# A change to a kernel

A Trainium2 kernel in raw Bass. Each change is traced through the code before it is run; then its result is given, and at the end why.

## The inputs

From the reference program:

~~~python
kernel_name = 'mk_recurrent_d1_jaxref_r8_1e2448'
~~~

The reference program's inputs, by name, type and shape:

~~~text
L0_attn_hidden_states: float32 [2, 512, 512]
L0_attn_in_proj_w: float32 [18560, 512]
L0_attn_conv_w: float32 [10240, 1, 4]
L0_attn_conv_b: float32 [10240]
L0_attn_dt_bias: float32 [128]
L0_attn_D: float32 [128]
L0_attn_norm_w: float32 [8192]
L0_attn_out_proj_w: float32 [512, 8192]
L0_ffn_w1: int32 [5504, 64]
L0_ffn_s1: float32 [11008]
L0_ffn_w2: int32 [5504, 64]
L0_ffn_s2: float32 [11008]
L0_ffn_w3: int32 [5504, 64]
L0_ffn_s3: float32 [11008]
~~~

## The kernel

This version passes the check below. Parts that the changes do not touch are left out, as marked.

~~~python
from contextlib import ExitStack
import concourse.bass as bass
from concourse import mybir
ALU = mybir.AluOpType
ACT = mybir.ActivationFunctionType
F32 = mybir.dt.float32
R32 = mybir.dt.float32r
I32 = mybir.dt.int32
P = 128
SEQS, SEQ, DIM = 2, 512, 512
KT = DIM // P
HEADS, HD = 128, 64
GROUPS, CHUNK = 8, 128
INTER = HEADS * HD
GCH = INTER // GROUPS
HALF = GCH // 2
GH = HEADS // GROUPS
NC = SEQ // CHUNK
TT = SEQS * SEQ // P
CONVS = GCH // P + 2
TILES = GCH // P
BODIES = SEQS * GROUPS
NQ = 4
Q_DT, Q_DEC, Q_CS, Q_CD = range(NQ)
EPS = 1e-5
DT_MIN, DT_MAX = 0.001, 100.0
HIDDEN = 1376
MT = HIDDEN // P
MREST = HIDDEN - MT * P
SH = 4
Q_BUFS = (2, 1, 1)
LN_TILES = [(0, 2), (2, 4), (4, 8)]
X_POS = [0, 2, 4, 5, 6, 7, 8, 9]
BC_POS = [1, 3]
class Body:
    def __init__(self, n, seq, group):
        self.n, self.seq, self.group = n, seq, group
    def plus(self, d):
        m = self.seq + d
        if m == self.seq:
            return self
        return Body(self.n + d, m % SEQS, self.group + m // SEQS if m // SEQS else self.group)
    def exists(self):
        return not isinstance(self.n, int) or 0 <= self.n < BODIES
    def is_number(self, n):
        return isinstance(self.n, int) and self.n == n
def at(body, k, d):
    k += d
    return body.plus(k // TILES), k % TILES
def wait(eng, sem, count):
    if isinstance(count, int) and count <= 0:
        return
    eng.wait_ge(sem, count)
FILL, DRAIN = Body(-1, 1, -1), Body(BODIES, 0, GROUPS)
def over_bodies(eng, step, ahead=None, drain=None):
    for n in range(BODIES):
        for k in range(TILES):
            step(Body(n, n % SEQS, n // SEQS), k)
            if n == BODIES - 1 and ahead:
                ahead(k)
    for k in range(3):
        if drain:
            drain(k)
        step(DRAIN, k)
def group_exists(group):
    return not isinstance(group, int) or 0 <= group < GROUPS
def gate_piece(body, k):
    if body.seq == 1 and k >= 2:
        group, pos = body.group + 1, k - 2
    elif body.seq == 0 and k < 2:
        group, pos = body.group, k + 6
    else:
        return []
    return [(group, pos)] if group_exists(group) else []
def out_piece(body, k):
    return [(body.group, k)] if body.seq == 0 and body.exists() else []
def bc_piece(body, k):
    nx = body.plus(1)
    return [(nx, k // 2 - 1)] if k in (2, 4) and nx.exists() else []
def split_mm(pe, dst, terms):
    for i, (a_hi, a_lo, b_hi, b_lo) in enumerate(terms):
        pe.matmul(dst, a_hi, b_hi, start=(i == 0), stop=False)
        pe.matmul(dst, a_hi, b_lo, start=False, stop=False)
        mm = pe.matmul(dst, a_lo, b_hi, start=False, stop=(i == len(terms) - 1))
    return mm
def by_head(ap):
    return ap.rearrange("p (c j d) -> p c j d", j=2, d=HD)
def per_token(hp, q, k, chunks):
    return (hp[:, q, k, :].rearrange("p (j c) -> p c j", j=2)[:, 0:chunks, :].unsqueeze(3)
            .broadcast_to((P, chunks, 2, HD)))
def build(nc, x, w_conv, w_gate, w_out, w_dt, conv_p, norm_p, head_p, consts, w1q, w1s, w3q, w3s,
          w2q, w2s, shifts, out):
    x_t = x.rearrange("b (t p) d -> (b t) p d", p=P)
    out_t = out.rearrange("b (t p) d -> (b t) p d", p=P)
    cs_d = nc.dram_tensor("cs_d", (SEQS, HEADS, SEQ), F32).ap()
    e_d = nc.dram_tensor("e_d", (SEQS, HEADS, SEQ), F32).ap()
    hp_d = nc.dram_tensor("hp_d", (SEQS, P, NQ, GROUPS, TILES, 2 * NC), F32).ap()
    mamba_d = nc.dram_tensor("mamba_d", (TT, P, DIM), F32).ap()
    with ExitStack() as ctx:
        def sem(name):
            return ctx.enter_context(nc.semaphore(name))
        def alloc(stack, name, shape, dt=F32):
            return stack.enter_context(nc.sbuf_tensor(name, [P] + shape, dt))
        sh = alloc(ctx, "sh", [2, SH], I32)
        rstd = alloc(ctx, "rstd", [NC])
        rstd_sum = alloc(ctx, "rstd_sum", [NC])
        neg_half = alloc(ctx, "neg_half", [8])
        one = alloc(ctx, "one", [1])
        nw_all = alloc(ctx, "nw_all", [GROUPS, TILES])
        dc_all = alloc(ctx, "dc_all", [GROUPS, TILES])
        cw_all = alloc(ctx, "cw_all", [GROUPS, CONVS, 5])
        alloc(ctx, "to_line", [40])
        ident = alloc(ctx, "ident", [P])
        mask = alloc(ctx, "mask", [P])
        xn_hi = alloc(ctx, "xn_hi", [KT, SEQS * SEQ], R32)
        xn_lo = alloc(ctx, "xn_lo", [KT, SEQS * SEQ], R32)
        main = ExitStack()
        conv_hi = [alloc(main, f"conv_hi{i}", [KT, P], R32) for i in range(3)]
        conv_lo = [alloc(main, f"conv_lo{i}", [KT, P], R32) for i in range(3)]
        raw_x = alloc(main, "raw_x", [2, DIM])
        raw_b = alloc(main, "raw_b", [DIM])
        raw_g = alloc(main, "raw_g", [DIM])
        raw_o = alloc(main, "raw_o", [DIM])
        z = alloc(main, "z", [3, SEQ])
        b_t = alloc(main, "b_t", [SEQ])
        gate_hi = [alloc(main, f"gate_hi{h}", [KT, HALF], R32) for h in range(2)]
        gate_lo = [alloc(main, f"gate_lo{h}", [KT, HALF], R32) for h in range(2)]
        c_t = alloc(main, "c_t", [2, SEQ])
        xt = alloc(main, "xt", [4, SEQ])
        gm = alloc(main, "gm", [NC, CHUNK])
        b_tok = alloc(main, "b_tok", [NC, P])
        gate = alloc(main, "gate", [4, SEQ])
        lm = [alloc(main, f"lm{i}", [2 * NC, CHUNK]) for i in range(3)]
        hp = [alloc(main, f"hp{h}", [NQ, TILES, 2 * NC]) for h in range(2)]
        pre = ExitStack()
        x_in = alloc(pre, "x_in", [TT, DIM])
        stage = alloc(pre, "stage", [NQ, GROUPS, TILES, 2 * NC])
        wdt_raw = alloc(pre, "wdt_raw", [KT, P])
        wdt_hi = alloc(pre, "wdt_hi", [KT, P], R32)
        qt = [alloc(pre, f"qt{q}", [TT, CHUNK]) for q in range(NQ)]
        ecs = alloc(pre, "ecs", [TT, CHUNK])
        soft = alloc(pre, "soft", [TT, CHUNK])
        wdt_lo = alloc(pre, "wdt_lo", [KT, P], R32)
        heads = alloc(pre, "heads", [3])
        d_row = alloc(pre, "d_row", [P])
        pick = alloc(pre, "pick", [2, P // 2])
        bn = alloc(pre, "bn", [TT, 6])
        mv = alloc(pre, "mv", [TT, 2])
        ln_r = alloc(pre, "ln_r", [TT])
        ones = alloc(pre, "ones", [CHUNK])
        pre.close()
        wout_hi, wout_lo = [], []
        for h in range(2):
            wout_hi.append(alloc(main, f"wout_hi{h}", [4, DIM], R32))
            wout_lo.append(alloc(main, f"wout_lo{h}", [4, DIM], R32))
            if h == 0:
                acc = alloc(main, "acc", [TT, DIM])
        sq = alloc(main, "sq", [SEQ])
        sq_sum = alloc(main, "sq_sum", [SEQ])
        y_hi = alloc(main, "y_hi", [2, SEQ], R32)
        y_lo = alloc(main, "y_lo", [2, SEQ], R32)
        yt = alloc(main, "yt", [2, SEQ])
        ec = [alloc(main, f"ec{i}", [(NC - 1) * CHUNK]) for i in range(2)]
        xdt = alloc(main, "xdt", [NC * P])
        xw = alloc(main, "xw", [(NC - 1) * P])
        state = alloc(main, "state", [NC - 1, P])
        main.close()
        q_raw = [[alloc(ctx, f"q_raw{i}{k}", [DIM], I32) for k in range(Q_BUFS[i])] for i in range(3)]
        q_s = [[alloc(ctx, f"q_s{i}{k}", [DIM]) for k in range(Q_BUFS[i])] for i in range(3)]
        up_hi = [[alloc(ctx, f"up_hi{i}{k}", [KT, P], R32) for k in range(2)] for i in range(2)]
        up_lo = [[alloc(ctx, f"up_lo{i}{k}", [KT, P], R32) for k in range(2)] for i in range(2)]
        w2_hi = alloc(ctx, "w2_hi", [MT + 1, DIM], R32)
        w2_lo = alloc(ctx, "w2_lo", [MT + 1, DIM], R32)
        h_hi = alloc(ctx, "h_hi", [MT + 1, SEQS * SEQ], R32)
        h_lo = alloc(ctx, "h_lo", [MT + 1, SEQS * SEQ], R32)
        fa = alloc(ctx, "fa", [2, DIM])
        fh = alloc(ctx, "fh", [2, DIM])
        bank = [ctx.enter_context(nc.psum_tensor(f"bank{i}", [P, 512], F32)) for i in range(8)]
        ps_a, ps_g, ps_x, ps_y = bank[0:4]
        ps_o = bank[4:8]
        qt_bank = bank[4:8]
        x_in_s = [sem(f"x_in_s{i}") for i in range(TT)]
        ident_in = sem("ident_in")
        small_in = sem("small_in")
        wdt_in = sem("wdt_in")
        bn_done = sem("bn_done")
        lnr_done = sem("lnr_done")
        xn_done = sem("xn_done")
        xnt_done = sem("xnt_done")
        xnhi_done = sem("xnhi_done")
        xnlo_done = sem("xnlo_done")
        wdt_s = sem("wdt_s")
        wdtlo_s = sem("wdtlo_s")
        dtp_done = sem("dtp_done")
        pick_done = sem("pick_done")
        dmm_done = sem("dmm_done")
        dc_done = sem("dc_done")
        pa = sem("pa")
        pd = sem("pd")
        dt_done, wg_done = sem("dt_done"), sem("wg_done")
        qt_tr = sem("qt_tr")
        qt_ev = sem("qt_ev")
        cs_out = [sem(f"cs_out{b}") for b in range(SEQS)]
        e_out = [sem(f"e_out{b}") for b in range(SEQS)]
        hp0_ev = sem("hp0_ev")
        hp_out = sem("hp_out")
        init_p = sem("init_p")
        rawx_in = [sem(f"rawx_in{i}") for i in range(2)]
        rawb_in = sem("rawb_in")
        rawg_in = sem("rawg_in")
        gate0_in = [sem(f"gate0_in{i}") for i in range(4)]
        rawo_in = sem("rawo_in")
        hp_in = [sem(f"hp_in{i}") for i in range(2)]
        row_in = [sem(f"row_in{i}") for i in range(3)]
        ec_in = [sem(f"ec_in{i}") for i in range(2)]
        whi_x, whi_b, whi_g, whi_o = sem("whi_x"), sem("whi_b"), sem("whi_g"), sem("whi_o")
        ws_o = sem("ws_o")
        wlo_x, wlo_b, wlo_g, wlo_o = sem("wlo_x"), sem("wlo_b"), sem("wlo_g"), sem("wlo_o")
        xp_done, bp_done = sem("xp_done"), sem("bp_done")
        tap0_x, tap0_b = sem("tap0_x"), sem("tap0_b")
        taps_x, taps_b = sem("taps_x"), sem("taps_b")
        xs_done, bs_done = sem("xs_done"), sem("bs_done")
        gate_done = sem("gate_done")
        gev_done = sem("gev_done")
        gs_done = sem("gs_done")
        gm_mm, gm_done = sem("gm_mm"), sem("gm_done")
        bt_mm, bt_done = sem("bt_mm"), sem("bt_done")
        ss_mm, rs_done, rv_done = sem("ss_mm"), sem("rs_done"), sem("rv_done")
        tx_done = sem("tx_done")
        xdt_done, xw_done = sem("xdt_done"), sem("xw_done")
        min_done, exp_done, sc_done = sem("min_done"), sem("exp_done"), sem("sc_done")
        yd_done, yo_done = sem("yd_done"), sem("yo_done")
        st_mm, st0_done, st1_done, st_done = sem("st_mm"), sem("st0_done"), sem("st1_done"), sem("st_done")
        y1_done, t0_done, add_done, yg_done = sem("y1_done"), sem("t0_done"), sem("add_done"), sem("yg_done")
        hi_done, lo_done, sq_done, sqa_done = sem("hi_done"), sem("lo_done"), sem("sq_done"), sem("sqa_done")
        o_done = sem("o_done")
        zero_done = sem("zero_done")
        acc_done = sem("acc_done")
        mamba_out = sem("mamba_out")
        q_in = [[sem(f"q_in{i}{k}") for k in range(Q_BUFS[i])] for i in range(3)]
        sh_in = sem("sh_in")
        nib_done = [sem(f"nib_done{i}") for i in range(3)]
        val_done = [sem(f"val_done{i}") for i in range(3)]
        fhi_done = [sem(f"fhi_done{i}") for i in range(3)]
        flo_done = [sem(f"flo_done{i}") for i in range(3)]
        up_done = sem("up_done")
        fs_done = sem("fs_done")
        fm_done = sem("fm_done")
        hhi_done = sem("hhi_done")
        hlo_done = sem("hlo_done")
        dn_done = sem("dn_done")
        g_done = sem("g_done")
        r1_done = sem("r1_done")
        r2_done = sem("r2_done")
        s_in = [sem(f"s_in{i}") for i in range(2)]
        o_out = [sem(f"o_out{i}") for i in range(2)]
        def sums(body):
            return ps_x if body.is_number(BODIES - 1) else ps_g
        half = [slice(NC * b, NC * (b + 1)) for b in range(SEQS)]
        def token_steps(eng, b):
            eng.wait_ge(pa, (N_SOFT + N_EXPS) * b + N_SOFT)
            eng.wait_ge(pd, N_PD * b + 1)
            eng.tensor_tensor(qt[Q_DT][:, half[b], :], qt[Q_DT][:, half[b], :], ecs[:, half[b], :],
                              ALU.add).then_inc(dt_done, 1)
            eng.wait_ge(dt_done, 3 * b + 1)
            eng.tensor_scalar(qt[Q_DT][:, half[b], :], qt[Q_DT][:, half[b], :], DT_MIN, DT_MAX, ALU.max,
                              ALU.min).then_inc(dt_done, 1)
            eng.wait_ge(dt_done, 3 * b + 2)
            eng.tensor_scalar(qt[Q_CD][:, half[b], :], qt[Q_DT][:, half[b], :], heads[:, 2:3], None,
                              ALU.mult).then_inc(dt_done, 1)
        block = ctx.enter_context(nc.Block())
        N_SOFT = 3
        N_EXPS = NC + 1
        N_PD = 1 + NC
        def gate_raw_tile(group, pos):
            return [raw_g[:, :], raw_o[:, :], gate[:, 2, :], gate[:, 3, :]][pos] if group == 0 and pos < 4 else raw_g[:, :]
        def wait_gate_piece(eng, group, pos):
            if group == 0 and pos < 4:
                eng.wait_ge(gate0_in[pos], 16)
            else:
                eng.wait_ge(rawg_in, 16 * (8 * group + pos - 3))
        def z_bc(body, i):
            return xt[:, 3, :] if body.n == 0 and i == 1 else z[:, 2, :]
        def gate_bank(body, k):
            return ps_g if body.exists() else (ps_y if k == 6 else ps_x)
        def wait_hp(eng, body):
            if body.n == 0:
                eng.wait_ge(hp0_ev, NQ)
            else:
                eng.wait_ge(hp_in[body.seq], 16 * (body.group + body.seq))
        def store_out(sp, t):
            sp.wait_ge(r2_done, t + 1)
            h = col_parts(t)[0]
            sp.dma_start(out_t[t][:, h], fh[:, t % 2, h]).then_inc(o_out[t % 2], 16)
        @block.sync
        def _(sp):
            for t in range(NC):
                sp.dma_start(x_in[:, t, :], x_t[t]).then_inc(x_in_s[t], 16)
            def load_hp(body):
                wait(sp, st_done, TILES * (body.n - 1))
                sp.dma_start(hp[body.seq][:, :, :, :], hp_d[body.seq, :, :, body.group]).then_inc(hp_in[body.seq], 16)
            def load_rows(body, k):
                bd, kr = at(body, k, 3)
                if bd.exists():
                    m = TILES * bd.n + kr
                    if bd.n < SEQS and kr == 0:
                        sp.wait_ge(cs_out[bd.n], 16)
                    wait(sp, yd_done, m - 2)
                    sp.dma_start(lm[m % 3][:, :, :].rearrange("p (j c) l -> p j (c l)", j=2),
                                 cs_d[bd.seq, GH * bd.group + 2 * kr:GH * bd.group + 2 * kr + 2, :]
                                 .partition_broadcast(P)).then_inc(row_in[m % 3], 16)
            def step(body, k):
                for bd, i in bc_piece(body, k + 1):
                    wait(sp, wlo_b, 2 * bd.n + i)
                    sp.dma_start(raw_b[:, :], w_conv[bd.group, BC_POS[i]]).then_inc(rawb_in, 16)
                bx, kx = at(body, k, 5)
                if bx.exists():
                    if kx > 0:
                        wait(sp, wlo_x, TILES * bx.n + kx - 1)
                    sp.dma_start(raw_x[:, kx % 2, :], w_conv[bx.group, X_POS[kx]]).then_inc(rawx_in[kx % 2], 16)
                nx = body.plus(1)
                if k == 3 and nx.exists() and body.n > 0:
                    load_hp(nx)
                load_rows(body, k)
                bd, ke = at(body, k, 1)
                if bd.exists():
                    if bd.n < SEQS and ke == 0:
                        sp.wait_ge(e_out[bd.n], 16)
                    wait(sp, add_done, TILES * bd.n + ke - 1)
                    for j in range(2):
                        sp.dma_start(ec[ke % 2][HD * j:HD * j + HD, :],
                                     e_d[bd.seq, GH * bd.group + 2 * ke + j, CHUNK:SEQ].partition_broadcast(HD)
                                     ).then_inc(ec_in[ke % 2], 16)
                bd, k1 = at(body, k, 1)
                for group, pos in out_piece(bd, k1):
                    wait(sp, wlo_o, TILES * group + pos)
                    if group == 0 and pos == 0:
                        sp.wait_ge(wlo_g, 2)
                    sp.dma_start(raw_o[:, :], w_out[group, pos]).then_inc(rawo_in, 16)
                for group, pos in gate_piece(bd, k1):
                    wait(sp, wlo_g, 8 * group + pos)
                    sp.dma_start(raw_g[:, :], w_gate[group, pos]).then_inc(rawg_in, 16)
                if k == 4 and body.is_number(0):
                    sp.wait_ge(hp_out, 16 * SEQS)
                    load_hp(nx)
                if k == 4 and body.is_number(BODIES - 1):
                    sp.wait_ge(acc_done, NC * (BODIES - 1))
                    sp.dma_start(mamba_d[0:NC].rearrange("t p d -> p t d"), acc[:, 0:NC, :]).then_inc(mamba_out, 16)
            def load_x(kx):
                wait(sp, wlo_x, kx - 1)
                sp.dma_start(raw_x[:, kx % 2, :], w_conv[0, X_POS[kx]]).then_inc(rawx_in[kx % 2], 16)
            def load_gate(pos):
                if pos < 4:
                    sp.dma_start(gate_raw_tile(0, pos), w_gate[0, pos]).then_inc(gate0_in[pos], 16)
                else:
                    sp.wait_ge(wlo_g, 1 if pos == 4 else pos)
                    sp.dma_start(raw_g[:, :], w_gate[0, pos]).then_inc(rawg_in, 16)
            sp.dma_start(wdt_raw[:, :, :], w_dt).then_inc(wdt_in, 16)
            sp.dma_start(raw_b[:, :], w_conv[0, BC_POS[0]]).then_inc(rawb_in, 16)
            load_gate(0)
            load_x(0)
# ... lines 362 to 376 left out
            def load_up(m, k, m_rows, parts=(0, 1)):
                for i in parts:
                    wq, ws = ((w1q, w1s), (w3q, w3s))[i]
                    kb = k % Q_BUFS[i]
                    wait(sp, flo_done[i], m + 1 - Q_BUFS[i])
                    v = [up_cols(t, m_rows) for t in (q_raw[i][kb], q_s[i][kb])]
                    sp.dma_start(v[0], wq[:, :, bass.ds(m * P, m_rows)]).then_inc(q_in[i][kb], 16)
                    sp.dma_start(v[1], ws[:, :, bass.ds(m * P, m_rows)]).then_inc(q_in[i][kb], 16)
            def load_down(m, m_rows):
                wait(sp, flo_done[2], m)
                sp.dma_start(q_raw[2][0][0:m_rows, :], w2q[bass.ds(m * P, m_rows), :]).then_inc(q_in[2][0], 16)
                sp.dma_start(q_s[2][0][0:m_rows, :], w2s[bass.ds(m * P, m_rows), :]).then_inc(q_in[2][0], 16)
            def ahead(s):
                if s == 4:
                    sp.wait_ge(xp_done, TILES * BODIES)
                    load_up(0, 0, P)
                if s == 5:
                    load_up(1, 1, P, (0,))
                    load_down(0, P)
                if s == 7:
                    load_up(1, 1, P, (1,))
# ... lines 398 to 401 left out
            def load_q(m, k, rows):
                load_up(m, k, rows)
                load_down(m - 1, P)
# ... lines 405 to 420 left out
        def _(pe):
            def fp32_chunks(dst, lhs, rhs, chunks):
                for c in chunks:
                    mm = pe.matmul(dst[:, c * P:(c + 1) * P], lhs(c), rhs(c), start=True, stop=True)
                return mm
            def project_bc(bd, i):
                pe.wait_ge(wlo_b, 2 * bd.n + i + 1)
                t = slice(bd.seq * SEQ, (bd.seq + 1) * SEQ)
                split_mm(pe, ps_g[:, :], [
                    (conv_hi[2][:, q, :], conv_lo[2][:, q, :], xn_hi[:, q, t], xn_lo[:, q, t])
                    for q in range(KT)]).then_inc(bp_done, 1)
            def y_off(body, k):
                n = TILES * body.n + k
                pv, kp = at(body, k, -1)
                if pv.exists():
                    pe.wait_ge(st_done, n)
                    pe.wait_ge(y1_done, n)
                    fp32_chunks(ps_y, lambda c: state[:, c - 1, :], lambda c: c_t[:, pv.seq, c * P:(c + 1) * P],
                                range(1, NC)).then_inc(yo_done, 1)
            def conv(body, k):
                bd, kx = at(body, k, 3)
                if bd.exists():
                    m = TILES * bd.n + kx
                    pe.wait_ge(wlo_x, m + 1)
                    wait(pe, taps_x, 3 * m)
                    t = slice(bd.seq * SEQ, (bd.seq + 1) * SEQ)
                    split_mm(pe, ps_a[:, :], [
                        (conv_hi[kx % 2][:, q, :], conv_lo[kx % 2][:, q, :], xn_hi[:, q, t], xn_lo[:, q, t])
                        for q in range(KT)]).then_inc(xp_done, 1)
            def y_diag(body, k):
# ... lines 451 to 469 left out
            def gate_mm(body, k):
                nx = body.plus(1)
                bd, kg = at(body, k, 2)
                if bd.exists():
# ... lines 474 to 486 left out
                    split_mm(pe, gate_bank(body, k)[:, :], [
                        (gate_hi[kg // 4][:, q, o], gate_lo[kg // 4][:, q, o], xn_hi[:, q, t], xn_lo[:, q, t])
                        for q in range(KT)]).then_inc(gate_done, 1)
            def out_mm(body, k):
# ... lines 491 to 552 left out
            def turn_x(body, k):
                n = TILES * body.n + k
                bd, k1 = at(body, k, 1)
                if bd.exists():
                    pe.wait_ge(xs_done, TILES * bd.n + k1 + 1)
                    wait(pe, st_done, n + 1)
                    for c in range(NC):
                        mm = pe.transpose(ps_x[:, c * P:(c + 1) * P], xt[:, k1 % 4, c * P:(c + 1) * P], ident[:, :])
                    mm.then_inc(tx_done, 1)
# ... lines 562 to 592 left out
            def turn(t):
                pe.wait_ge(xn_done, t + 1)
                wait(pe, xnlo_done, t - 3)
                for k in range(KT):
                    mm = pe.transpose(bank[4 + t % 4][:, k * P:(k + 1) * P], x_in[:, t, k * P:(k + 1) * P], ident[:, :])
                mm.then_inc(xnt_done, 1)
            def steps_dt(b, dst):
                t = slice(b * SEQ, (b + 1) * SEQ)
                pe.wait_ge(xnhi_done, NC * (b + 1))
                for w in (wdt_hi, wdt_lo):
                    for k in range(KT):
                        pe.matmul(dst[:, :], w[:, k, :], xn_hi[:, k, t], start=(w is wdt_hi and k == 0), stop=False)
                pe.wait_ge(xnlo_done, NC * (b + 1))
                for k in range(KT):
                    mm = pe.matmul(dst[:, :], wdt_hi[:, k, :], xn_lo[:, k, t], start=False, stop=(k == KT - 1))
                mm.then_inc(dtp_done, 1)
            def turn_q(b):
                for q in range(NQ):
                    for c in range(NC):
                        mm = pe.transpose(qt_bank[q][:, c * P:(c + 1) * P], qt[q][:, NC * b + c, :], ident[:, :])
                    mm.then_inc(qt_tr, 1)
            def second_values():
                pe.wait_ge(wg_done, 4)
                pe.wait_ge(qt_ev, NQ)
                turn_q(1)
# ... lines 618 to 650 left out
            def up(m, k, rows, b, i, last=1):
                t = slice(b * SEQ, (b + 1) * SEQ)
                pe.wait_ge(flo_done[i], m + 1)
                wait(pe, fm_done, 2 * m - 2 + b)
                mm = split_mm(pe, bank[4 * k + 2 * b + i][0:rows, :], [
                    (up_hi[i][k][:, kk, 0:rows], up_lo[i][k][:, kk, 0:rows], xn_hi[:, kk, t], xn_lo[:, kk, t])
                    for kk in range(KT)])
                if i == last:
                    mm.then_inc(up_done, 1)
# ... lines 660 to 663 left out
            def tile(m, k, rows):
                for b in range(SEQS):
                    for i in range(2):
                        up(m, k, rows, b, i)
# ... lines 668 to 686 left out
        def _(act):
            def round_x(body, k):
                bd, kx = at(body, k, 4)
                if bd.exists():
                    m = TILES * bd.n + kx
                    act.wait_ge(rawx_in[kx % 2], 16 * (TILES // 2 * bd.n + kx // 2 + 1))
                    wait(act, xp_done, m - 1)
                    act.activation(conv_hi[kx % 2][:, :, :], raw_x[:, kx % 2, :].rearrange("p (k j) -> p k j", k=KT),
                                   ACT.Copy).then_inc(whi_x, 1)
            def raw_bc(body, k):
                nx = body.plus(1)
                if k in (4, 5) and nx.exists():
                    i = k - 4
                    act.wait_ge(bp_done, 2 * nx.n + i + 1)
                    if not nx.is_number(0):
                        wait(act, bs_done, 2 * nx.n + i)
                    pos = BC_POS[i]
                    act.activation(z_bc(nx, i), ps_g[:, :], ACT.Identity, scale=cw_all[:, nx.group, pos, 3:4],
                                   bias=cw_all[:, nx.group, pos, 4:5]).then_inc(tap0_b, 1)
            def round_bc(body, k):
                for bd, i in bc_piece(body, k):
                    act.wait_ge(rawb_in, 16 * (2 * bd.n + i + 1))
                    wait(act, bp_done, 2 * bd.n + i)
                    act.activation(conv_hi[2][:, :, :], raw_b[:, :].rearrange("p (k j) -> p k j", k=KT),
                                   ACT.Copy).then_inc(whi_b, 1)
            def round_gate(body, k):
                for group, pos in gate_piece(body, k):
                    wait_gate_piece(act, group, pos)
                    wait(act, gate_done, 2 * TILES * (group - 1) + TILES + (4 if pos < 4 else 8))
                    act.activation(gate_hi[pos // 4][:, pos % 4, :], raw_g[:, :], ACT.Copy).then_inc(whi_g, 1)
            def round_out(body, k):
                for group, pos in out_piece(body, k):
# ... lines 719 to 733 left out
            def weights(body, k):
                round_x(body, k)
                raw_bc(body, k)
                round_bc(body, k)
                round_gate(body, k)
                round_out(body, k)
            def work_a(body, k):
                bd, k1 = at(body, k, 1)
                if bd.exists():
                    m = TILES * bd.n + k1
                    if k1 == 0:
                        wait_hp(act, bd)
                    act.wait_ge(min_done, m + 1)
                    for u in range(2 * NC):
                        e = act.activation(lm[m % 3][:, u, :], lm[m % 3][:, u, :], ACT.Exp,
                                           bias=hp[bd.seq][:, Q_CS, k1, u:u + 1])
                    e.then_inc(exp_done, 1)
            def silu_gate(bd, kg):
                m = TILES * bd.n + kg
                act.wait_ge(gev_done, m + 1)
                act.activation(gate[:, kg % 4, :], gate[:, kg % 4, :], ACT.Silu).then_inc(gs_done, 1)
            def silu_x(bd, kx):
                m = TILES * bd.n + kx
                act.wait_ge(taps_x, 3 * m + 3)
                wait(act, y1_done, m - 3)
                act.activation(xt[:, kx % 4, :], z[:, kx % 2, :], ACT.Silu).then_inc(xs_done, 1)
            def gate_raw(body, k):
                bd, kg = at(body, k, 2)
                if bd.exists():
                    m = TILES * bd.n + kg
                    act.wait_ge(gate_done, m + 1)
                    wait(act, yg_done, m - 3)
                    act.activation(gate[:, kg % 4, :], gate_bank(body, k)[:, :], ACT.Copy).then_inc(gev_done, 1)
            def silu_bc(nx, i):
                act.wait_ge(taps_b, 3 * (2 * nx.n + i) + 3)
                if i == 0:
                    wait(act, bt_mm, nx.n)
                else:
                    wait(act, yo_done, TILES * (nx.n - 1))
                act.activation(b_t[:, :] if i == 0 else c_t[:, nx.seq, :], z_bc(nx, i), ACT.Silu
                               ).then_inc(bs_done, 1)
            def raw_x_conv(body, k):
                bd, kx = at(body, k, 3)
                if bd.exists():
                    m = TILES * bd.n + kx
                    pos = X_POS[kx]
                    act.wait_ge(xp_done, m + 1)
                    wait(act, xs_done, m - 1)
                    act.activation(z[:, kx % 2, :], ps_a[:, :], ACT.Identity, scale=cw_all[:, bd.group, pos, 3:4],
                                   bias=cw_all[:, bd.group, pos, 4:5]).then_inc(tap0_x, 1)
            def silus(body, k):
                nx = body.plus(1)
                for d in range(2):
                    bd, kg = at(body, k, d)
                    if bd.exists():
                        silu_gate(bd, kg)
                bd, kx = at(body, k, 2)
                if bd.exists():
                    silu_x(bd, kx)
                if k in (4, 6) and nx.exists():
                    silu_bc(nx, k // 2 - 2)
            def late_silu(body, k):
                bd, kx = at(body, k, 3)
                if bd.exists():
                    silu_x(bd, kx)
            def work_b(body, k):
                raw_x_conv(body, k)
                rest(body, k)
# ... lines 802 to 822 left out
            def step(body, k):
                work_a(body, k)
                weights(body, k)
                work_b(body, k)
            def round_xn(b):
                for t in range(NC * b, NC * b + NC):
                    act.wait_ge(xnt_done, t + 1)
                    act.activation(xn_hi[:, :, t * P:(t + 1) * P],
                                   bank[4 + t % 4][:, :].rearrange("p (k j) -> p k j", k=KT), ACT.Copy
                                   ).then_inc(xnhi_done, 1)
            def softplus(b, src):
                soft_exp(b, src)
                soft_ln(b)
            def soft_exp(b, src):
                n_pa = (N_SOFT + N_EXPS) * b
                if b == 0:
                    act.wait_ge(small_in, 16 * 4)
                act.wait_ge(dtp_done, b + 1)
                act.activation(qt[Q_DEC][:, half[b], :].rearrange("p c l -> p (c l)"), src[:, :],
                               ACT.Abs, bias=heads[:, 0:1]).then_inc(pa, 1)
                act.wait_ge(pa, n_pa + 1)
                act.activation(soft[:, half[b], :], qt[Q_DEC][:, half[b], :], ACT.Exp, scale=-1.0).then_inc(pa, 1)
            def soft_ln(b):
                act.wait_ge(pa, (N_SOFT + N_EXPS) * b + 2)
                act.activation(ecs[:, half[b], :], soft[:, half[b], :], ACT.Ln, bias=1.0).then_inc(pa, 1)
            def send_sums(b):
                act.wait_ge(pd, N_PD * (b + 1))
                act.dma_start(cs_d[b].rearrange("h (c l) -> h c l", c=NC), qt[Q_CS][:, half[b], :]).then_inc(cs_out[b], 16)
            def decays(b):
                act.activation(ecs[:, half[b], :], qt[Q_CS][:, half[b], :], ACT.Exp).then_inc(pa, 1)
                for c in range(NC * b, NC * b + NC):
                    act.activation(qt[Q_DEC][:, c, :], qt[Q_CS][:, c, :], ACT.Exp, bias=qt[Q_CS][:, c, CHUNK - 1:CHUNK],
                                   scale=-1.0).then_inc(pa, 1)
                act.wait_ge(pa, (N_SOFT + N_EXPS) * b + N_SOFT + 1)
                act.dma_start(e_d[b].rearrange("h (c l) -> h c l", c=NC), ecs[:, half[b], :]).then_inc(e_out[b], 16)
            def stage_hp(b):
                if b:
                    act.wait_ge(hp_out, 16 * b)
                for q in (Q_CS, Q_CD):
                    act.wait_ge(qt_tr, NQ * b + q + 1)
                    act.activation(stage[:, q, :, :, :].rearrange("p g k (j c) -> p c (g k) j", c=NC),
                                   qt_bank[q][:, :].rearrange("p (c u j) -> p c u j", c=NC, j=2),
                                   ACT.Copy, scale=-1.0 if q == Q_CS else 1.0).then_inc(qt_ev, 1)
            def first_hp():
                for q in range(NQ):
                    act.wait_ge(qt_tr, q + 1)
                    act.activation(hp[0][:, q, :, :].rearrange("p k (j c) -> p c k j", c=NC),
                                   qt_bank[q][:, :].rearrange("p (c g k j) -> p g c k j", c=NC, g=GROUPS, j=2)[:, 0],
                                   ACT.Copy, scale=-1.0 if q == Q_CS else 1.0).then_inc(hp0_ev, 1)
# ... lines 872 to 910 left out
            def send_hp(k):
                for b in range(SEQS):
                    if k == 2 * b + 1:
                        act.wait_ge(qt_ev, NQ * (b + 1))
                        act.dma_start(hp_d[b], stage[:, :, :, :, :]).then_inc(hp_out, 16)
# ... lines 916 to 938 left out
            def step(body, k):
                if body.n == 0 and k < 4:
                    first_steps(body, k)
                else:
                    work_a(body, k)
                    weights(body, k)
                    work_b(body, k)
            def unpack(m, k, h, rows, parts):
                for i in parts:
                    act.wait_ge(val_done[i], m + 1)
                    if i < 2:
                        wait(act, up_done, 2 * m - 2)
                        act.activation(up_hi[i][k][:, :, 0:rows],
                                       up_cols(q_s[i][k % Q_BUFS[i]], rows),
                                       ACT.Copy).then_inc(fhi_done[i], 1)
                    else:
                        act.activation(w2_hi[0:rows, m, :], q_s[i][0][0:rows, :], ACT.Copy).then_inc(fhi_done[i], 1)
            def ahead(s):
                if s == 5:
                    act.wait_ge(bs_done, 2 * BODIES)
                    act.wait_ge(wlo_g, 8 * GROUPS)
                    act.wait_ge(wlo_o, TILES * GROUPS)
                if s in (5, 6):
                    unpack(0, 0, 0, P, UP[s - 5:s - 4])
            def drain(k):
                if k == 1:
                    unpack(1, 1, 0, P, UP)
# ... lines 966 to 968 left out
            def silus_up(m, k, rows):
                for b in range(SEQS):
                    act.wait_ge(up_done, 2 * m + b + 1)
                    wait(act, fm_done, 2 * m + b - 1)
                    act.activation(fa[0:rows, b, :], bank[4 * k + 2 * b][0:rows, :], ACT.Silu).then_inc(fs_done, 1)
            def hidden(m, k, rows):
                for b in range(SEQS):
                    act.wait_ge(fm_done, 2 * m + b + 1)
                    act.activation(h_hi[0:rows, m, b * SEQ:(b + 1) * SEQ], fh[0:rows, b, :],
                                   ACT.Copy).then_inc(hhi_done, 1)
# ... lines 979 to 991 left out
            def taps(bd, pos, dst, src, ready, done, i):
                dve.wait_ge(ready, i + 1)
                for d in range(1, 4):
                    if d > 1:
                        dve.wait_ge(done, 3 * i + d - 1)
                    dve.scalar_tensor_tensor(dst[:, d:SEQ], src[:, 0:SEQ - d], cw_all[:, bd.group, pos, 3 - d:4 - d],
                                             dst[:, d:SEQ], ALU.mult, ALU.add).then_inc(done, 1)
            def mask_gm(body, k):
                n = TILES * body.n + k
                nx = body.plus(1)
                if k == 7 and nx.exists():
                    dve.wait_ge(gm_mm, nx.n + 1)
                    wait(dve, sc_done, n + 1)
                    dve.tensor_tensor(gm[:, :, :], ps_g[:, :].rearrange("p (c l) -> p c l", c=NC),
                                      mask[:, :].unsqueeze(1).broadcast_to((P, NC, CHUNK)), ALU.mult
                                      ).then_inc(gm_done, 1)
            def smallest(body, k):
                bd, kr = at(body, k, 2)
                if bd.exists():
                    m = TILES * bd.n + kr
                    if kr == 0:
                        wait_hp(dve, bd)
                    dve.wait_ge(row_in[m % 3], 16 * (m // 3 + 1))
                    dve.scalar_tensor_tensor(lm[m % 3][:, :, :],
                                             hp[bd.seq][:, Q_CS, kr, :].unsqueeze(2).broadcast_to((P, 2 * NC, CHUNK)),
                                             -1.0, lm[m % 3][:, :, :], ALU.mult, ALU.min).then_inc(min_done, 1)
            def scores(body, k):
                bd, k1 = at(body, k, 1)
                if bd.exists():
                    m = TILES * bd.n + k1
                    dve.wait_ge(exp_done, m + 1)
                    if k1 == 0:
                        dve.wait_ge(gm_done, bd.n + 1)
                    lm_c = lm[m % 3][:, :, :].rearrange("p (j c) l -> p j (c l)", j=2)
                    dve.scalar_tensor_tensor(lm_c, lm_c, 1.0, gm[:, :, :].rearrange("p c l -> p (c l)").unsqueeze(1)
                                             .broadcast_to((P, 2, SEQ)), ALU.mult, ALU.mult).then_inc(sc_done, 1)
# ... lines 1028 to 1108 left out
            def moments(g):
                for t in range(*LN_TILES[g]):
                    dve.wait_ge(x_in_s[t], 16)
                    dve.bn_stats(bn[:, t, :], x_in[:, t, :]).then_inc(bn_done, 1)
            def combine(g):
                first, end = LN_TILES[g]
                for t in range(first, end):
                    dve.wait_ge(bn_done, first + t + 1)
                    dve.bn_aggr(mv[:, t, :], bn[:, t, :]).then_inc(bn_done, 1)
            def norm(g):
                dve.wait_ge(lnr_done, 2 * g + 2)
                for t in range(*LN_TILES[g]):
                    dve.tensor_scalar(x_in[:, t, :], x_in[:, t, :], mv[:, t, 0:1], ln_r[:, t:t + 1], ALU.subtract,
                                      ALU.mult).then_inc(xn_done, 1)
            def low_xn(b):
                for t in range(NC * b, NC * b + NC):
                    dve.wait_ge(xnhi_done, t + 1)
                    o = slice(t * P, (t + 1) * P)
                    dve.tensor_tensor(xn_lo[:, :, o], bank[4 + t % 4][:, :].rearrange("p (k j) -> p k j", k=KT),
                                      xn_hi[:, :, o].bitcast(F32), ALU.subtract).then_inc(xnlo_done, 1)
            def relu_dt(b, src):
                dve.wait_ge(pa, (N_SOFT + N_EXPS) * b + 1)
                dve.tensor_scalar(qt[Q_DT][:, half[b], :].rearrange("p c l -> p (c l)"), src[:, :],
                                  heads[:, 0:1], 0.0, ALU.add, ALU.max).then_inc(pd, 1)
            def cumulate(b):
                dve.wait_ge(dt_done, 3 * (b + 1))
                for c in range(NC * b, NC * b + NC):
                    dve.tensor_tensor_scan(qt[Q_CS][:, c, :], ones[:, :], qt[Q_CD][:, c, :], 0.0, ALU.mult,
                                           ALU.add).then_inc(pd, 1)
            def stage_hp(b):
                if b:
                    dve.wait_ge(hp_out, 16 * b)
                for q in (Q_DT, Q_DEC):
                    dve.wait_ge(qt_tr, NQ * b + q + 1)
                    if b == 0:
                        dve.wait_ge(hp0_ev, q + 1)
                    dve.tensor_copy(stage[:, q, :, :, :].rearrange("p g k (j c) -> p c (g k) j", c=NC),
                                    qt_bank[q][:, :].rearrange("p (c u j) -> p c u j", c=NC, j=2)).then_inc(qt_ev, 1)
# ... lines 1147 to 1204 left out
            def ahead(s):
                if s in (5, 6):
                    unpack(0, 0, 0, P, UP[s - 5:s - 4])
            def drain(k):
                if k == 1:
                    unpack(1, 1, 0, P, UP)
            over_bodies(dve, step, ahead, drain=drain)
            unpack(0, 0, 0, P, DOWN)
            def hidden(m, k, rows):
                for b in range(SEQS):
                    dve.wait_ge(fs_done, 2 * m + b + 1)
                    wait(dve, hlo_done, 2 * m + b - 1)
                    dve.tensor_tensor(fh[0:rows, b, :], bank[4 * k + 2 * b + 1][0:rows, :], fa[0:rows, b, :],
                                      ALU.mult).then_inc(fm_done, 1)
# ... lines 1219 to 1228 left out
        def _(pool):
            pool.memset(neg_half[:, :], -0.5).then_inc(init_p, 1)
            pool.memset(one[:, :], 1.0).then_inc(init_p, 1)
            def deviation(g):
                t = slice(*LN_TILES[g])
                pool.wait_ge(bn_done, 2 * LN_TILES[g][1])
                pool.tensor_scalar(ln_r[:, t], mv[:, t, 1], EPS, None, ALU.add).then_inc(lnr_done, 1)
                if g == 0:
                    pool.wait_ge(init_p, 1)
                pool.wait_ge(lnr_done, 2 * g + 1)
                pool.tensor_tensor(ln_r[:, t], ln_r[:, t], neg_half[:, t], ALU.pow).then_inc(lnr_done, 1)
            def weigh(b):
                pool.wait_ge(pa, (N_SOFT + N_EXPS) * (b + 1))
                pool.wait_ge(pd, N_PD * (b + 1))
                pool.tensor_tensor(qt[Q_DEC][:, half[b], :], qt[Q_DEC][:, half[b], :], qt[Q_DT][:, half[b], :],
                                   ALU.mult).then_inc(wg_done, 1)
                pool.tensor_copy(qt[Q_CD][:, half[b], :],
                                 ecs[:, half[b], CHUNK - 1:CHUNK].broadcast_to((P, NC, CHUNK))).then_inc(wg_done, 1)
            def low_x(kx):
                pool.wait_ge(whi_x, kx + 1)
                pool.tensor_tensor(conv_lo[kx % 2][:, :, :], raw_x[:, kx % 2, :].rearrange("p (k j) -> p k j", k=KT),
                                   conv_hi[kx % 2][:, :, :].bitcast(F32), ALU.subtract).then_inc(wlo_x, 1)
            def low_bc(i):
                pool.wait_ge(whi_b, i + 1)
                pool.tensor_tensor(conv_lo[2][:, :, :], raw_b[:, :].rearrange("p (k j) -> p k j", k=KT),
                                   conv_hi[2][:, :, :].bitcast(F32), ALU.subtract).then_inc(wlo_b, 1)
            def split_gate(pos):
                wait_gate_piece(pool, 0, pos)
                pool.tensor_copy(gate_hi[pos // 4][:, pos % 4, :], gate_raw_tile(0, pos)).then_inc(whi_g, 1)
                pool.wait_ge(whi_g, pos + 1)
                pool.tensor_tensor(gate_lo[pos // 4][:, pos % 4, :], gate_raw_tile(0, pos),
                                   gate_hi[pos // 4][:, pos % 4, :].bitcast(F32), ALU.subtract).then_inc(wlo_g, 1)
            def low_y(body, k):
                n = TILES * body.n + k
                kp = at(body, k, -1)[1]
                pool.wait_ge(hi_done, n)
                wait(pool, o_done, n - 2)
                pool.tensor_tensor(y_lo[:, kp % 2, :], yt[:, kp % 2, :], y_hi[:, kp % 2, :].bitcast(F32),
                                   ALU.subtract).then_inc(lo_done, 1)
            def step(body, k):
# ... lines 1269 to 1285 left out
                if bd.exists():
                    pool.wait_ge(whi_x, TILES * bd.n + kx + 1)
                    pool.tensor_tensor(conv_lo[kx % 2][:, :, :],
                                       raw_x[:, kx % 2, :].rearrange("p (k j) -> p k j", k=KT),
                                       conv_hi[kx % 2][:, :, :].bitcast(F32), ALU.subtract).then_inc(wlo_x, 1)
                if n == 2:
                    weigh(1)
                for bd, i in bc_piece(body, k):
                    pool.wait_ge(whi_b, 2 * bd.n + i + 1)
                    pool.tensor_tensor(conv_lo[2][:, :, :], raw_b[:, :].rearrange("p (k j) -> p k j", k=KT),
                                       conv_hi[2][:, :, :].bitcast(F32), ALU.subtract).then_inc(wlo_b, 1)
                if n == 1:
                    pool.wait_ge(pd, SEQS * N_PD)
                for group, pos in gate_piece(body, k):
                    pool.wait_ge(whi_g, 8 * group + pos + 1)
                    pool.tensor_tensor(gate_lo[pos // 4][:, pos % 4, :], raw_g[:, :],
                                       gate_hi[pos // 4][:, pos % 4, :].bitcast(F32), ALU.subtract).then_inc(wlo_g, 1)
                for group, pos in out_piece(body, k):
                    pool.wait_ge(whi_o, TILES * group + pos + 1)
# ... lines 1305 to 1336 left out
            def unpack(m, k, h, rows, parts):
                for i in parts:
                    pool.wait_ge(fhi_done[i], m + 1)
                    if i < 2:
                        pool.tensor_tensor(up_lo[i][k][:, :, 0:rows], up_cols(q_s[i][k % Q_BUFS[i]], rows), up_hi[i][k][:, :, 0:rows].bitcast(F32),
                                           ALU.subtract).then_inc(flo_done[i], 1)
                    else:
                        pool.tensor_tensor(w2_lo[0:rows, m, :], q_s[i][0][0:rows, :], w2_hi[0:rows, m, :].bitcast(F32),
                                           ALU.subtract).then_inc(flo_done[i], 1)
            def ahead(s):
                if s in (5, 6):
                    unpack(0, 0, 0, P, UP[s - 5:s - 4])
            def drain(k):
                if k == 2:
                    unpack(1, 1, 0, P, UP)
# ... lines 1352 to 1354 left out
            def hidden(m, k, rows):
                for b in range(SEQS):
                    t = slice(b * SEQ, (b + 1) * SEQ)
                    pool.wait_ge(hhi_done, 2 * m + b + 1)
                    pool.tensor_tensor(h_lo[0:rows, m, t], fh[0:rows, b, :], h_hi[0:rows, m, t].bitcast(F32),
                                       ALU.subtract).then_inc(hlo_done, 1)
            staggered(pool, unpack, hidden)
def up_cols(t, rows):
    return t[:, :].rearrange("p (k j) -> p k j", k=KT)[:, :, 0:rows]
def over_tiles(eng, tile, first=1):
    if first == 1:
        tile(1, 1, P)
    with eng.Fori(1, MT // 2) as i:
        for k in range(2):
            tile(i * 2 + k, k, P)
    tile(MT, MT % 2, MREST)
def col_parts(t):
    return [slice(0, DIM // 2), slice(DIM // 2, DIM)] if t == TT - 1 else [slice(0, DIM)]
UP, DOWN = (0, 1), (2,)
# ... lines 1374 to 1393 left out
def kernel(**inputs):
# ... lines 1395 to 1404 left out
    def conv_order(x, b, c, axis):
        parts = np.split(x, 8, axis)
        return np.concatenate([parts[0], b, parts[1], c] + parts[2:], axis)
    w_conv = conv_order(x_w, b_w, c_w, 2).reshape(KT, P, GROUPS, CONVS, P).transpose(2, 3, 1, 0, 4)
    w_gate = g_w.reshape(KT, P, GROUPS, 2, HALF).transpose(2, 3, 0, 1, 4)
    w_out = a["attn_out_proj_w"].T.reshape(GROUPS, 8, P, DIM)
    w_dt = wt[:, 2 * INTER + 2 * GROUPS * P:].reshape(KT, P, HEADS).transpose(1, 0, 2)
# ... lines 1412 to 1420 left out
    def up(w, s):
        q = w.reshape(HIDDEN, KT, 64).transpose(2, 1, 0)
        sc = s.reshape(HIDDEN, KT, 2).transpose(2, 1, 0)
        return (np.broadcast_to(q[None], (2, 64, KT, HIDDEN)).reshape(P, KT, HIDDEN),
                np.broadcast_to(sc[:, None], (2, 64, KT, HIDDEN)).reshape(P, KT, HIDDEN))
# ... lines 1426 to 1437 left out
    for name, v in ins.items():
        arrays[name + "_dram"] = v = keep(v)
        args[name] = nc.dram_tensor(name + "_dram", v.shape, mybir.dt.from_np(v.dtype), kind="ExternalInput").ap()
    args["out"] = nc.dram_tensor("out_dram", (SEQS, SEQ, DIM), F32, kind="ExternalOutput").ap()
# ... lines 1442 to 1444 left out
~~~

## The check

Each version is built for the chip and then run in the instruction-level simulator with its race detector on. The run must end, and the outputs must be finite and agree with the reference within bounds. A version can fail by a data race, a semaphore race, a deadlock, NaN or inf, wrong values, a read of memory that it has not written, or a refusal by the build. The simulator fills memory that was never written with NaN and refuses most reads of bytes that still belong to an earlier tile.

## Change 1, to the kernel above

~~~diff
--- before.py
+++ after.py
@@ -115,16 +115,31 @@
         xn_hi = alloc(ctx, "xn_hi", [KT, SEQS * SEQ], R32)
         xn_lo = alloc(ctx, "xn_lo", [KT, SEQS * SEQ], R32)
         main = ExitStack()
-        conv_hi = [alloc(main, f"conv_hi{i}", [KT, P], R32) for i in range(3)]
-        conv_lo = [alloc(main, f"conv_lo{i}", [KT, P], R32) for i in range(3)]
+        def shift(name):
+            alloc(main, name, [8])
+        conv_hi, conv_lo = [], []
+        for i in range(3):
+            if i == 1:
+                shift("sh_ch")
+            conv_hi.append(alloc(main, f"conv_hi{i}", [KT, P], R32))
+        for i in range(3):
+            if i < 2:
+                shift(f"sh_cl{i}")
+            conv_lo.append(alloc(main, f"conv_lo{i}", [KT, P], R32))
         raw_x = alloc(main, "raw_x", [2, DIM])
         raw_b = alloc(main, "raw_b", [DIM])
         raw_g = alloc(main, "raw_g", [DIM])
         raw_o = alloc(main, "raw_o", [DIM])
         z = alloc(main, "z", [3, SEQ])
         b_t = alloc(main, "b_t", [SEQ])
-        gate_hi = [alloc(main, f"gate_hi{h}", [KT, HALF], R32) for h in range(2)]
-        gate_lo = [alloc(main, f"gate_lo{h}", [KT, HALF], R32) for h in range(2)]
+        gate_hi, gate_lo = [], []
+        for h in range(2):
+            shift(f"sh_gh{h}")
+            gate_hi.append(alloc(main, f"gate_hi{h}", [KT, HALF], R32))
+        for h in range(2):
+            shift(f"sh_gl{h}")
+            gate_lo.append(alloc(main, f"gate_lo{h}", [KT, HALF], R32))
+        shift("sh_c")
         c_t = alloc(main, "c_t", [2, SEQ])
         xt = alloc(main, "xt", [4, SEQ])
         gm = alloc(main, "gm", [NC, CHUNK])
@@ -141,6 +156,7 @@
         ecs = alloc(pre, "ecs", [TT, CHUNK])
         soft = alloc(pre, "soft", [TT, CHUNK])
         wdt_lo = alloc(pre, "wdt_lo", [KT, P], R32)
+        alloc(pre, "sh_h", [40])
         heads = alloc(pre, "heads", [3])
         d_row = alloc(pre, "d_row", [P])
         pick = alloc(pre, "pick", [2, P // 2])
@@ -152,12 +168,15 @@
         wout_hi, wout_lo = [], []
         for h in range(2):
             wout_hi.append(alloc(main, f"wout_hi{h}", [4, DIM], R32))
+            shift(f"sh_o{h}")
             wout_lo.append(alloc(main, f"wout_lo{h}", [4, DIM], R32))
+            shift(f"sh_p{h}")
             if h == 0:
                 acc = alloc(main, "acc", [TT, DIM])
         sq = alloc(main, "sq", [SEQ])
         sq_sum = alloc(main, "sq_sum", [SEQ])
         y_hi = alloc(main, "y_hi", [2, SEQ], R32)
+        shift("sh_y")
         y_lo = alloc(main, "y_lo", [2, SEQ], R32)
         yt = alloc(main, "yt", [2, SEQ])
         ec = [alloc(main, f"ec{i}", [(NC - 1) * CHUNK]) for i in range(2)]
~~~

### Trace

1. Hunks in order.
- Hunk 1 adds 8-word pads (`shift`) before conv_hi1, conv_lo0, conv_lo1, gate_hi0/1, gate_lo0/1 and c_t, so main's later tensors move up by 8 to 64 words.
- Hunk 2 adds `alloc(pre, "sh_h", [40])` before heads, inside pre.
- Hunk 3 adds pads after wout_hi0, wout_lo0, wout_hi1, wout_lo1 and y_hi.
- No instruction, wait or semaphore changes. Only addresses move, and therefore which tensors of `pre`, of late `main` and of the last phase share bytes.

2. Space, in words, taking 32-byte rounding. The constants end at 608, ident and mask at 864, and xn_lo at 9056.
- Before: main reaches 34656 at `pre`, and the post-`pre` tensors end at 53088 words = 212352 B.
- The pads that survive `pre.close()` are 8+4+1 = 13, or 104 words, giving 53192 words = 212768 B.
- The SBUF page of the Trainium skill gives 224 − 16 ≈ 208 KiB, so only a small margin remains. The last phase still ends at 53088. It fits on this sum.

3. New places in `pre`, which now starts at 34720:
- x_in 34720–38816, stage –40864, wdt_raw –41376, wdt_hi –41888;
- qt0 –42912, qt1 –43936, qt2 –44960, qt3 –45984;
- ecs –47008, soft –48032, wdt_lo –48544, sh_h –48584, heads and the rest –49048.

New places after `pre.close()`:
- wout_hi0 34720–36768, wout_lo0 36776–38824, acc 38832–42928;
- wout_hi1 42928–44976, wout_lo1 44984–47032;
- sq 47040, sq_sum 47552–48064, y_hi 48064–49088, y_lo from 49096.

Before, wout_lo0 ended exactly where x_in ended (38752). Now its last 8 words are the first 8 words of stage.

4. Does sh_h matter? y_hi[0] is 48064–48576 and heads start at 48584. Without the pad, heads at 48544 would fall into y_hi[0]. With it, heads through ones stay under y_hi[1], as before. The pad preserves that pairing, and y_lo begins past 49048.

5. acc's last 16 words now reach qt1 chunk 0, which `turn_q(0)` reads. acc tile 7 already lay on qt0's second half, which `turn_q(1)` reads later on PE. The TensorE page says matmuls complete in program order, so an order that protected the old bytes covers these. The zeroing itself is left out.

6. wout_hi1 pos 5 is now 43440–43952, touching qt2 words 0–16. `send_sums(0)` reads those by DMA. SP waits `cs_out[0]` in `load_rows` during the fill, and only later loads raw_o for pos 5. That load feeds `rawo_in`, though `round_out` itself is partly left out. pos 7 reaches qt3 words 0–16, and ACT's `stage_hp(1)` waits `qt_tr` for Q_CD before that. Both settle in favour of the change.

7. wout_lo1 pos 6 is 46008–46520, so it takes ecs words 24–536. Words 512–536 belong to b=1, read by the `e_out[1]` DMA. SP waits `e_out[1]` only at body 0, k=7, while pos 6 is loaded at k=5. The old pos 7 lay on that half and was loaded at k=6, so a wait sufficient for it must be in left-out lines. Whether it also precedes pos 6 cannot be read, so this remains open.

8. sq_sum takes 32 words of wdt_lo. The `steps_dt` matmuls come well before the y values that feed the squares, so the order runs through PE's later results.

9. Last phase, addresses unchanged.
- q_s10 (12128–12640) now touches conv_lo2. SP's `sp.wait_ge(xp_done, TILES * BODIES)` follows all x and B/C projections on PE.
- up_lo00 (15200–15712) touches z[0]'s tail. kx=6's silu precedes kx=7's on ACT.
- up_hi10 touches raw_g, and ACT waits `wlo_g, 8 * GROUPS`. up_hi11 touches raw_o, covered by `wlo_o`.
- h_lo m=0..3 meets each acc tile no earlier than before.

These close.

10. fa starts at 51040, and yt is now 50120–51144, so fa[:,0] covers yt[1]'s last 104 words. Pool's `low_y` reads yt[1] for kp=7 in the drain. ACT's `silus_up` waits `up_done` ≥ 1. Whether PE puts that `up` after the `out_mm` that consumes `lo_done` is left out, so this is a second open exposure.

11. The stage overlap. wout_lo0[:, 3, 504:512] shares bytes with stage[:, Q_DT, group 0, tile 0]. For body 0, `out_piece` gives pos = k, so Pool writes wout_lo0 pos 3 at k=3, behind `pool.wait_ge(whi_o, TILES * group + pos + 1)`, that is whi_o ≥ 4.

Stage for b=1 is filled by `stage_hp(1)`, with DVE writing Q_DT. ACT sends it in `send_hp`: `if k == 2 * b + 1`, so b=1 goes at k=3, after `act.wait_ge(qt_ev, NQ * (b + 1))` = 8. The DMA reads all of stage and raises hp_out to 32.

12. Is there an edge from hp_out = 32 to Pool's pos 3? SP waits `hp_out, 16 * SEQS` at body 0, k=4. The raw_o load for pos 3 is SP's step k=2 (`at(body, k, 1)`), before that wait, so `rawo_in` carries nothing of it. `act.wait_ge(hp_out, 16 * b)` in `stage_hp` asks only for 16 (b=0).

`whi_o` comes from ACT, but it does not show that the DMA has finished. The DMA page gives only the full completion count as proof. Pool's `pd` wait at n=1 and `weigh(1)` at n=2 concern the scans and decays, not stage.

13. Could old waits have covered it? wout_lo0 lay only on x_in, which needed no hp_out. acc lay on stage and did need it, but acc can be zeroed later than k=3. A Pool hp_out wait in left-out lines before pos 3 would close this, but no printed line does. If the DMA loses, hp_d for sequence 1 takes weight residue in place of dt. The detector would report the unordered read and write first.

14. Weighing. Space, build legality and most last-phase overlaps hold. The likeliest first fault is Pool's wout_lo0 pos 3 write against the b=1 stage send in body 0. ecs under pos 6 and yt under fa rank behind it. The sh_h pad shows that overlaps were considered, which leaves some room for a hidden wait. The forecast is a data race.

Verdict before the run: it fails with a data race (chance of passing: 36 in 100).

### Result

The version read memory that it had not written, or went out of bounds.

~~~text
RuntimeError: Attempt to read data for sbuf tensor stage (id: 54) accessed memory that's potentially conflicting with
  - wout_lo0 (line 103, 
~~~

## Trying a fix

Step 11 found it: the cut message's stage read conflicting with wout_lo0 is the overlap 38816–38824, set off by sh_o0 and the earlier pads. Pads inside pre must restore the old pairings, curing steps 5–8 too; one before fa cures step 10.

~~~diff
--- before.py
+++ after.py
@@ -149,13 +149,18 @@
         hp = [alloc(main, f"hp{h}", [NQ, TILES, 2 * NC]) for h in range(2)]
         pre = ExitStack()
+        alloc(pre, "sh_x", [8])
         x_in = alloc(pre, "x_in", [TT, DIM])
+        alloc(pre, "sh_s", [8])
         stage = alloc(pre, "stage", [NQ, GROUPS, TILES, 2 * NC])
         wdt_raw = alloc(pre, "wdt_raw", [KT, P])
         wdt_hi = alloc(pre, "wdt_hi", [KT, P], R32)
-        qt = [alloc(pre, f"qt{q}", [TT, CHUNK]) for q in range(NQ)]
+        qt = [alloc(pre, f"qt{q}", [TT, CHUNK]) for q in range(NQ - 1)]
+        alloc(pre, "sh_q", [8])
+        qt.append(alloc(pre, f"qt{NQ - 1}", [TT, CHUNK]))
         ecs = alloc(pre, "ecs", [TT, CHUNK])
+        alloc(pre, "sh_t", [8])
         soft = alloc(pre, "soft", [TT, CHUNK])
         wdt_lo = alloc(pre, "wdt_lo", [KT, P], R32)
-        alloc(pre, "sh_h", [40])
+        alloc(pre, "sh_h", [8])
         heads = alloc(pre, "heads", [3])
         d_row = alloc(pre, "d_row", [P])
@@ -193,4 +198,5 @@
         h_hi = alloc(ctx, "h_hi", [MT + 1, SEQS * SEQ], R32)
         h_lo = alloc(ctx, "h_lo", [MT + 1, SEQS * SEQ], R32)
+        alloc(ctx, "sh_f", [104])
         fa = alloc(ctx, "fa", [2, DIM])
         fh = alloc(ctx, "fh", [2, DIM])
~~~

x_in becomes 34728–38824 and stage starts at 38832 with acc. qt3 starts with wout_lo1 at 44984, soft with sq at 47040, wdt_lo with y_hi at 48064; heads stays at 48584. fa starts at 51144, where yt ends, so both phases end at 53192 words, within 53248. wout_hi0 touches only earlier x_in tiles. Shifted main tensors under the unmoved weight tiles of the last phase remain the risk; printed orders mostly cover them, so a pass is likely. Chance of passing: 88 in 100.

The patched version passed the check.

The run confirms that the patched layout passes, not that each pad is needed; no hunk ran alone, and no chip ran it. The overlap is cured, not silenced. `sh_h` gives 32 words to four pads.

"and the earlier pads" is false: they move `pre` too. So is "wout_hi0 touches only earlier x_in tiles": position p covers 504 words of tile p. acc tile 1 still meets `h_lo` m=0 by 80 words. No printed line orders that pair, so for it the try rests on left-out lines and on the pass.

## Why change 1 failed

The rule comes from the check's description: the simulator refuses most reads of bytes that still belong to an earlier tile. In the original kernel both boundaries were word 38752, so the tensors only touched and no order between that weight write and the send was needed. On a chip harm is possible (not run): a weight written after DVE fills those words and before the send reads them would put residue into `hp_d`.

The trace in hindsight. The place was found: steps 3, 11 and 12 give the right words, tensors and missing wait. The wrong step is 13: "The detector would report the unordered read and write first." It assumed that a race report precedes the ownership check. A whole-tensor DMA of `stage`, whose first bytes `wout_lo0` can own, is the case that the check's text describes, so that class deserved the forecast.

Steps 7 and 10 left two suspicions open. The patched version removes both exposures: `ecs` starts at 46008 with `wout_lo1` position 6, which therefore covers only the b=0 half of `ecs`, and `fa` starts where `yt` ends. Its pass therefore does not tell whether either was a fault.

One line of step 9 is false: "h_lo m=0..3 meets each acc tile no earlier than before." acc tile 1 (39344–39856) now meets h_lo m=0, which starts at 39776; before, tile 1 ended at 39776 and met h_hi m=10. The patched version keeps this overlap and passes, so it is not the cause.

To carry over. When padding is inserted into one of two allocation stacks that reuse the same bytes, recompute each pair of boundaries that used to coincide. Where the new tenant's write to a new overlap is not ordered after the old tenant's last read of those bytes, expect a fault: this simulator can refuse the read if the write has run first, or the race detector can report the pair, whether the read covers the whole tensor or a part.
